# A change to a kernel

A Trainium2 kernel in raw Bass. Each change is traced through the code before it is run; then its result is given, and at the end why.

## The inputs

From the reference program:

~~~python
kernel_name = 'mk_dlrm_tower_d1_rec_r8_baf3f6'
~~~

The reference program's inputs, by name, type and shape:

~~~text
dense_ctx: float32 [512, 16]
ids: int32 [512, 39]
tbl_0: float32 [125000, 16]
tbl_1: float32 [1250, 16]
tbl_2: float32 [125000, 16]
tbl_3: float32 [125000, 16]
tbl_4: float32 [1000, 16]
tbl_5: float32 [1000, 16]
tbl_6: float32 [1000, 16]
tbl_7: float32 [12500, 16]
tbl_8: float32 [125000, 16]
tbl_9: float32 [125000, 16]
tbl_10: float32 [125000, 16]
tbl_11: float32 [1000, 16]
tbl_12: float32 [1250, 16]
tbl_13: float32 [12500, 16]
tbl_14: float32 [125000, 16]
tbl_15: float32 [125000, 16]
tbl_16: float32 [1000, 16]
tbl_17: float32 [1250, 16]
tbl_18: float32 [12500, 16]
tbl_19: float32 [1250, 16]
tbl_20: float32 [1250, 16]
tbl_21: float32 [1250, 16]
tbl_22: float32 [12500, 16]
tbl_23: float32 [125000, 16]
tbl_24: float32 [12500, 16]
tbl_25: float32 [12500, 16]
tbl_26: float32 [1000, 16]
tbl_27: float32 [1250, 16]
tbl_28: float32 [1000, 16]
tbl_29: float32 [12500, 16]
tbl_30: float32 [1000, 16]
tbl_31: float32 [1000, 16]
tbl_32: float32 [125000, 16]
tbl_33: float32 [125000, 16]
tbl_34: float32 [1000, 16]
tbl_35: float32 [1250, 16]
tbl_36: float32 [125000, 16]
tbl_37: float32 [12500, 16]
tbl_38: float32 [12500, 16]
W_top1: float32 [272, 512]
b_top1: float32 [512]
W_top2: float32 [512, 256]
b_top2: float32 [256]
W_top3: float32 [256, 1]
L0_rec_W0: float32 [128, 1521]
L0_rec_W1: float32 [128, 4992]
~~~

## The kernel

This version passes the check below. Parts that the changes do not touch are left out, as marked.

~~~python
from contextlib import ExitStack
import numpy as np
import concourse.bass as bass
from concourse import mybir
F32 = mybir.dt.float32
F32R = mybir.dt.float32r
I32 = mybir.dt.int32
ALU = mybir.AluOpType
ACT = mybir.ActivationFunctionType
P = 128
B, F, D, H = 512, 39, 16, 128
M1, M2, DENSE = 512, 256, 16
TILES = B // P
CB = 512 // D
COLS = P // CB
NG, GB = 4, 8
GF = F + 1
CHUNKS = 6
LEFT = F * (F + 1) // 2 - CHUNKS * P
STEPS = 4
SLOTS = COLS * STEPS
SPLIT = 2 * F
PARTS = 3
PF = F // PARTS
LAST = STEPS - 1
LROWS = 96
def base_fields():
    extra = list(range(LEFT, LEFT + P - 3 * F))
    return [p % 32 for p in range(96)] + [32 + (p % 7) for p in range(21)] + extra
def pair_tables():
    base = base_fields()
# ... lines 32 to 48 left out
            v = came[v]
    left = {v: sorted(out[v] - {v})[0] for v in range(LEFT)}
    rest = {v: sorted(out[v] - ({left[v]} if v in left else set())) for v in range(F)}
    partner = [[rest[base[p]].pop(0) for p in range(P)] for _ in range(CHUNKS)]
    return partner, left
def t_uses(first):
    uses = ([] if first else [("xT", -1)]) + [("eT", q) for q in range(4)] + [("base", 0)]
    for c in range(COLS):
        if c > 0:
            uses.append(("xT", c - 1))
        if c + 1 < COLS:
            uses.append(("base", c + 1))
        if c == 1 and not first:
            uses.append(("zT", 0))
        uses.append(("tr", c))
    return uses
T_FIRST, T_LATER, T_END = t_uses(True), t_uses(False), [("xT", -1), ("zT", 0)]
def count(tile, per_tile, k):
    return k if tile is None else tile * per_tile + (per_tile + k)
def t_count(tile, use, end=False):
    if tile is None:
        return T_FIRST.index(use) + 1
    return tile * len(T_LATER) + (len(T_FIRST) + (T_END if end else T_LATER).index(use) + 1)
def build(nc, ids, dense_t, sel, ident, ones_col, w0a, w0b, w1, wt1, wt2, wt3, b1, b2, tables, out):
    ctx = ExitStack()
    with ctx:
        def sb(name, shape, dt=F32):
            return ctx.enter_context(nc.sbuf_tensor(name, shape, dt))
        def ps(name, shape):
            return ctx.enter_context(nc.psum_tensor(name, shape, F32))
        def sem(name):
            return ctx.enter_context(nc.semaphore(name))
# ... lines 81 to 83 left out
        emb_split = sb("emb_split", [P, SPLIT, D])
        embT = sb("embT", [SPLIT, P, D], F32R)
        sel_r = sb("sel_r", [SPLIT, (CHUNKS + 2) * P], F32R)
        ident_sb = sb("ident_sb", [P, P])
# ... lines 88 to 117 left out
        sel_sb = prod[0:SPLIT, 2, :, :].rearrange("p a n -> p (a n)")
        h1 = prod[:, 0:2, :, :].rearrange("p s a n -> p (s a) n")
        h2 = prod[:, 2, :, :]
        sel_ps = [ps(f"sel_ps{i}", [P, 2, 512]) for i in range(2)]
        x1_ps = ps("x1_ps", [P, 512])
        t_ps = ps("t_ps", [P, 512])
        g_ps = ps("g_ps", [P, 512])
        z_ps = ps("z_ps", [P, 512])
        ids_in = sem("ids_in")
        consts_in = sem("consts_in")
        w1_in = sem("w1_in")
        tower_in = sem("tower_in")
        idx_ready = sem("idx_ready")
        look_up_begun = sem("look_up_begun")
# ... lines 132 to 136 left out
        w1_hi_done = sem("w1_hi_done")
        w1_lo_done = sem("w1_lo_done")
        diag_zero = sem("diag_zero")
        diag_ready = sem("diag_ready")
        emb_hi_done = sem("emb_hi_done")
        emb_lo_done = sem("emb_lo_done")
        t_full = sem("t_full")
        xT_hi_done = sem("xT_hi_done")
        t_free = sem("t_free")
        sel_done = sem("sel_done")
        mult_done = sem("mult_done")
        hi_done = sem("hi_done")
        lo_done = sem("lo_done")
        main_done = sem("main_done")
        x1_taken = sem("x1_taken")
        diag_in = [sem(f"diag_in{i}") for i in range(2)]
        g_done = sem("g_done")
        g_hi_done = sem("g_hi_done")
        g_taken = sem("g_taken")
        z_done = sem("z_done")
        z_part_done = sem("z_part_done")
        z_sum_done = sem("z_sum_done")
# ... lines 159 to 168 left out
        def _(sp):
# ... lines 170 to 173 left out
            sp.dma_start(w0b_sb, w0b).then_inc(consts_in, 16)
            sp.dma_start(ident_sb[:, :], ident).then_inc(consts_in, 16)
            sp.dma_start(ones_sb[:, :], ones_col).then_inc(consts_in, 16)
            for p in range(PARTS):
# ... lines 178 to 188 left out
            def diagonals(tile):
                for c in range(COLS):
                    sp.wait_ge(t_free, t_count(tile, ("tr", c)))
                    for g in range(GB):
                        rows = slice(g * D, (g + 1) * D)
                        sp.dma_start(e_diag[c % 2][rows, :, :, g, 0:F].bitcast(F32),
                                     e_rows[rows, :, :].rearrange("p n (s f) -> p n s f", s=2),
                                     ).then_inc(diag_in[c % 2], 16)
            diagonals(None)
            with sp.Fori(0, TILES - 1) as u:
# ... lines 199 to 203 left out
        def _(pool):
            pool.wait_ge(ids_in, 16)
            def look_up(tile):
                first = 0 if tile is None else (tile + 1) * F
                for p in range(PARTS):
                    if tile is not None:
                        pool.wait_ge(emb_lo_done, tile * PARTS + (p + 1))
                    nc.gpsimd.tensor_copy(idx[:, p * PF:(p + 1) * PF],
                                          ids_sb[:, bass.ds(first + p * PF, PF)]).then_inc(idx_ready, 1)
                    pool.wait_ge(idx_ready, count(tile, PARTS, p + 1))
                    pool.sem_inc(look_up_begun, 1)
                    for f in range(p * PF, (p + 1) * PF):
# ... lines 216 to 223 left out
        def _(pe):
            def selector(c):
                return sel_r[:, c * P:(c + 1) * P]
            def column(c):
                return embT[:, c * CB:(c + 1) * CB, :].rearrange("p b d -> p (b d)")
            def t_turn(tile, use, end=False):
                if tile is not None or use != T_FIRST[0]:
                    pe.wait_ge(t_free, count_before(tile, use, end))
            def count_before(tile, use, end):
                if tile is None:
                    return T_FIRST.index(use)
                return tile * len(T_LATER) + (len(T_FIRST) + (T_END if end else T_LATER).index(use))
            def transpose_emb(tile, q):
                t_turn(tile, ("eT", q))
                if q == 0:
                    pe.wait_ge(emb_lo_done, count(tile, PARTS, PARTS))
                for k in range(4):
                    mm = nc.tensor.transpose(t_ps[0:SPLIT, k * P:(k + 1) * P], emb_split[:, :, 4 * q + k],
                                             ident_sb[:, :])
                mm.then_inc(t_full, 1)
            def base_rows(tile, c):
                t_turn(tile, ("base", c))
                nc.tensor.matmul(t_ps[:, :], selector(0), column(c), start=True, stop=True).then_inc(t_full, 1)
            def emb_rows(tile, c):
                t_turn(tile, ("tr", c))
                for g in range(NG):
                    b0 = c * CB + g * GB
                    mm = nc.tensor.transpose(
                        t_ps[:, g * SPLIT:(g + 1) * SPLIT],
                        embT[:, b0:b0 + GB, :].rearrange("p b d -> p (b d)").bitcast(F32),
                        ident_sb[0:SPLIT, 0:SPLIT])
                mm.then_inc(t_full, 1)
            def transpose_x1(tile, c, end=False):
                t_turn(tile, ("xT", c), end)
                pe.wait_ge(x1_taken, count(tile, COLS, c + 1))
                for g in range(NG):
                    mm = nc.tensor.transpose(t_ps[:, g * P:(g + 1) * P], x1_sb[:, g * P:(g + 1) * P],
                                             ident_sb[:, :])
                mm.then_inc(t_full, 1)
            def partners(tile, n):
                c, s = divmod(n, STEPS)
                if tile is not None or n >= 2:
                    pe.wait_ge(mult_done, count(tile, SLOTS, n - 1))
                if n == 0:
                    pe.wait_ge(t_free, t_count(tile, ("eT", 3)))
                    if tile is None:
                        pe.wait_ge(sel_ready, 1)
                if s < LAST:
                    for a in range(2):
                        mm = nc.tensor.matmul(sel_ps[s % 2][:, a, :], selector(1 + 2 * s + a), column(c),
                                              start=True, stop=True)
                else:
                    mm = nc.tensor.matmul(sel_ps[s % 2][0:LROWS, 0, :], selector(1 + CHUNKS)[:, 0:LROWS],
                                          column(c), start=True, stop=True)
                mm.then_inc(sel_done, 1)
            def main(tile, n):
                c, s = divmod(n, STEPS)
                if tile is None and n == 0:
                    pe.wait_ge(w0_ready, 1)
                if s == 0 and (tile is not None or c > 0):
                    pe.wait_ge(x1_taken, count(tile, COLS, c))
                pe.wait_ge(lo_done, count(tile, SLOTS, n + 1))
                if s < LAST:
                    for a in range(2):
                        k = 2 * s + a
                        hi, lo = prod_hi[:, s, a, :], prod_lo[:, s, a, :]
                        nc.tensor.matmul(x1_ps[:, :], w0_hi[:, k, :], hi, start=(k == 0), stop=False)
                        nc.tensor.matmul(x1_ps[:, :], w0_hi[:, k, :], lo, start=False, stop=False)
                        mm = nc.tensor.matmul(x1_ps[:, :], w0_lo[:, k, :], hi, start=False, stop=False)
                else:
                    mm = nc.tensor.matmul(x1_ps[:, :], w0_hi[0:LROWS, CHUNKS, :], prod_hi[0:LROWS, s, 0, :],
                                          start=False, stop=True)
                mm.then_inc(main_done, 1)
            def gram(tile, c, g, end=False):
                if g == 0:
                    pe.wait_ge(t_free, t_count(tile, ("xT", c), end))
                    if c < 0:
                        pe.wait_ge(diag_in[1], tile * (2 * 16 * GB) + 2 * 16 * GB)
                    else:
                        pe.wait_ge(diag_in[c % 2], count(tile, 2 * 16 * GB, 16 * GB * (c // 2 + 1)))
                if tile is not None or c > 0 or g > 0:
                    pe.wait_ge(g_taken, count(tile, SLOTS, NG * c + g))
                o = g_ps[:, 0:GB * GF]
                e_hi = e_diag[c % 2][:, g, 0, :, :].rearrange("p b f -> p (b f)")
                e_lo = e_diag[c % 2][:, g, 1, :, :].rearrange("p b f -> p (b f)")
                nc.tensor.matmul(o, x1T_hi[:, g, :], e_hi, start=True, stop=False)
                nc.tensor.matmul(o, x1T_hi[:, g, :], e_lo, start=False, stop=False)
                nc.tensor.matmul(o, x1T_lo[:, g, :], e_hi, start=False, stop=True).then_inc(g_done, 1)
            def layer2(tile, j0, j1):
                if j0 == 0:
                    pe.wait_ge(g_taken, count(tile, SLOTS, 0))
                for j in range(j0, j1):
                    w = w1_hl[:, j, :, :].rearrange("p s h -> p (s h)")
                    nc.tensor.matmul(z_ps[:, 0:2 * H], gram_hi[:, j, :], w, start=(j == 0), stop=False)
                    mm = nc.tensor.matmul(z_ps[:, 0:2 * H], gram_lo[:, j, :], w, start=False,
                                          stop=(j == F - 1))
                if j1 == F:
                    mm.then_inc(z_done, 1)
            def transpose_z2(tile, end=False):
                t_turn(tile, ("zT", 0), end)
                pe.wait_ge(z_sum_done, tile + 1)
                nc.tensor.transpose(t_ps[:, 0:P], z2_rows[:, :], ident_sb[:, :]).then_inc(t_full, 1)
            def do_tile(tile):
                later = tile is not None
                if later:
                    transpose_x1(tile, -1)
                    gram(tile, -1, 0)
                    gram(tile, -1, 1)
                transpose_emb(tile, 0)
                if later:
                    gram(tile, -1, 2)
                transpose_emb(tile, 1)
                if later:
                    gram(tile, -1, 3)
                transpose_emb(tile, 2)
                transpose_emb(tile, 3)
                partners(tile, 0)
                base_rows(tile, 0)
                partners(tile, 1)
                if later:
                    layer2(tile, 0, 15)
                for n in range(SLOTS):
                    c, s = divmod(n, STEPS)
                    if s == 3 and c > 0:
                        gram(tile, c - 1, 2)
                    if n + 2 < SLOTS:
                        partners(tile, n + 2)
                    main(tile, n)
                    if c == 0 and later:
                        layer2(tile, 15 + 6 * s, 15 + 6 * (s + 1))
                    if s == 0 and c > 0:
                        transpose_x1(tile, c - 1)
                    if s == 1:
                        if c > 0:
                            gram(tile, c - 1, 0)
                        if c + 1 < COLS:
                            base_rows(tile, c + 1)
                        if c == 1 and later:
                            transpose_z2(tile)
                    if s == 2:
                        if c > 0:
                            gram(tile, c - 1, 1)
                        emb_rows(tile, c)
                    if s == 3 and c > 0:
                        gram(tile, c - 1, 3)
            pe.wait_ge(consts_in, 80)
            do_tile(None)
            pe.wait_ge(w1_lo_done, PARTS)
            with pe.Fori(0, TILES - 1) as u:
                do_tile(u)
            end = TILES - 1
            transpose_x1(end, -1, True)
            for g in range(NG):
                gram(end, -1, g, True)
            layer2(end, 0, F)
            transpose_z2(end, True)
            pe.wait_ge(tower_in, 7 * 16)
            pe.wait_ge(t_free, t_count(end, ("zT", 0), True))
            for m in range(M1 // P):
                o = sel_ps[m // 2][:, m % 2, :]
                cols = slice(m * P, (m + 1) * P)
                nc.tensor.matmul(o, wt1_sb[:, 0, cols], z1T[:, :], start=True, stop=False)
                nc.tensor.matmul(o, wt1_sb[:, 1, cols], z2T[:, :], start=False, stop=False)
                nc.tensor.matmul(o, wt1d_sb[:, cols], denseT[:, :], start=False, stop=True).then_inc(h1_ps_done, 1)
            for m in range(M2 // P):
                o = [x1_ps, g_ps][m]
                for k in range(M1 // P):
                    pe.wait_ge(h1_done, k + 1)
                    mm = nc.tensor.matmul(o[:, :], wt2_sb[:, k, m * P:(m + 1) * P], h1[:, k, :],
                                          start=(k == 0), stop=(k == M1 // P - 1))
                mm.then_inc(h2_ps_done, 1)
            for k in range(M2 // P):
                pe.wait_ge(h2_done, k + 1)
                mm = nc.tensor.matmul(t_ps[0:1, :], wt3_sb[:, k:k + 1], h2[:, k, :],
                                      start=(k == 0), stop=(k == M2 // P - 1))
            mm.then_inc(y_ps_done, 1)
        @block.scalar
        def _(act):
            def copy(o, i):
                return nc.scalar.activation(o, i, ACT.Copy)
            def split_emb(tile):
                for p in range(PARTS):
                    act.wait_ge(looked_up[p], count(tile, 16 * PF, 16 * PF))
                    fields = slice(p * PF, (p + 1) * PF)
                    copy(emb_split[:, fields, :].bitcast(F32R),
                         emb[:, p * PF * D:(p + 1) * PF * D].rearrange("p (f d) -> p f d", d=D),
                         ).then_inc(emb_hi_done, 1)
            def take_embT(tile, q):
                act.wait_ge(t_full, t_count(tile, ("eT", q)))
                copy(embT[:, :, 4 * q:4 * q + 4].rearrange("p b d -> p d b"),
                     t_ps[0:SPLIT, :].rearrange("p (d b) -> p d b", d=4)).then_inc(t_free, 1)
            def take_base(tile, c):
                act.wait_ge(t_full, t_count(tile, ("base", c)))
                if tile is not None or c >= 2:
                    act.wait_ge(mult_done, count(tile, SLOTS, STEPS * (c - 1)))
                copy(base_sb[:, c % 2, :], t_ps[:, :]).then_inc(t_free, 1)
            def take_emb_rows(tile, c):
                act.wait_ge(t_full, t_count(tile, ("tr", c)))
                if tile is not None or c > 0:
                    if c % 2:
                        act.wait_ge(diag_in[0], count(tile, 2 * 16 * GB, 16 * GB * (c // 2 + 1)))
                    else:
                        act.wait_ge(diag_in[1], count(tile, 2 * 16 * GB, 16 * GB * (c // 2)))
                copy(e_rows[:, :, :].rearrange("p n f -> p (n f)"), t_ps[:, 0:NG * SPLIT]).then_inc(t_free, 1)
            def take_x1T(tile, c, end=False):
                act.wait_ge(t_full, t_count(tile, ("xT", c), end))
                copy(x1T_hi[:, :, :].rearrange("p n h -> p (n h)"), t_ps[:, :]).then_inc(xT_hi_done, 1)
            def products_hi(tile, n):
                s = n % STEPS
                act.wait_ge(mult_done, count(tile, SLOTS, n + 1))
                if tile is not None or n >= STEPS:
                    act.wait_ge(main_done, count(tile, SLOTS, n - STEPS + 1))
                if s < LAST:
                    copy(prod_hi[:, s, :, :], prod[:, s, :, :]).then_inc(hi_done, 1)
                else:
                    copy(prod_hi[0:LROWS, s, 0, :], prod[0:LROWS, s, 0, :]).then_inc(hi_done, 1)
            def take_x1(tile, c):
                act.wait_ge(main_done, count(tile, SLOTS, STEPS * (c + 1)))
                copy(x1_sb[:, :], x1_ps[:, :]).then_inc(x1_taken, 1)
            def take_gram(tile, c, g):
                act.wait_ge(g_done, count(tile, SLOTS, NG * c + g + 1))
                if tile is not None and c == 0 and g == 0:
                    act.wait_ge(z_done, tile + 1)
                    act.wait_ge(z1_done, tile + 1)
                b0 = (c % COLS) * CB + g * GB
                copy(gram_hi[:, :, b0:b0 + GB].rearrange("p j b -> p b j"),
                     g_ps[:, 0:GB * GF].rearrange("p (b j) -> p b j", b=GB)).then_inc(g_hi_done, 1)
            def take_z2(tile):
                act.wait_ge(z_done, tile + 1)
                copy(z2_part[:, :], z_ps[:, H:2 * H]).then_inc(z_part_done, 1)
            def do_tile(tile):
                later = tile is not None
                if later:
                    take_x1T(tile, -1)
                    take_gram(tile, -1, 0)
                    take_gram(tile, -1, 1)
                split_emb(tile)
                take_embT(tile, 0)
                if later:
                    take_gram(tile, -1, 2)
                take_embT(tile, 1)
                if later:
                    take_gram(tile, -1, 3)
                take_embT(tile, 2)
                take_embT(tile, 3)
                take_base(tile, 0)
                products_hi(tile, 0)
                for n in range(SLOTS):
                    c, s = divmod(n, STEPS)
                    if s == 3 and c > 0:
                        take_gram(tile, c - 1, 2)
                    if n + 1 < SLOTS:
                        products_hi(tile, n + 1)
                    if s == 0 and c > 0:
                        take_x1T(tile, c - 1)
                    if s == 0 and c == 1 and later:
                        take_z2(tile)
                    if s == 1:
                        if c > 0:
                            take_gram(tile, c - 1, 0)
                        if c + 1 < COLS:
                            take_base(tile, c + 1)
                    if s == 2:
                        if c > 0:
                            take_gram(tile, c - 1, 1)
                        take_emb_rows(tile, c)
                    if s == 3:
                        take_x1(tile, c)
                        if c > 0:
                            take_gram(tile, c - 1, 3)
            act.wait_ge(w0_sum, 1)
            copy(w0_hi[:, :, :].rearrange("p k h -> p (k h)"), w0a_sb).then_inc(w0_hi_done, 1)
            for p in range(PARTS):
                act.wait_ge(w1_in, 16 * (p + 1))
                copy(w1_hl[:, p * PF:(p + 1) * PF, 0, :], w1_raw[:, :, :]).then_inc(w1_hi_done, 1)
            do_tile(None)
            with act.Fori(0, TILES - 1) as u:
                do_tile(u)
            end = TILES - 1
            take_x1T(end, -1, True)
            for g in range(NG):
                take_gram(end, -1, g)
            take_z2(end)
            act.wait_ge(tower_in, 7 * 16)
            for m in range(M1 // P):
                act.wait_ge(h1_ps_done, m + 1)
                nc.scalar.activation(h1[:, m, :], sel_ps[m // 2][:, m % 2, :], ACT.Relu,
                                     bias=b1_sb[:, m:m + 1]).then_inc(h1_done, 1)
            for m in range(M2 // P):
                act.wait_ge(h2_ps_done, m + 1)
                nc.scalar.activation(h2[:, m, :], [x1_ps, g_ps][m][:, :], ACT.Relu,
                                     bias=b2_sb[:, m:m + 1]).then_inc(h2_done, 1)
            act.wait_ge(y_ps_done, 1)
            copy(y_sb[:, :], t_ps[0:1, :]).then_inc(y_done, 1)
        @block.vector
        def _(dve):
            def subtract(o, whole, hi):
                return nc.vector.tensor_tensor(o, whole, hi, ALU.subtract)
            def split_emb(tile):
                for p in range(PARTS):
                    dve.wait_ge(emb_hi_done, count(tile, PARTS, p + 1))
                    subtract(emb_split[:, F + p * PF:F + (p + 1) * PF, :],
                             emb[:, p * PF * D:(p + 1) * PF * D].rearrange("p (f d) -> p f d", d=D),
                             emb_split[:, p * PF:(p + 1) * PF, :]).then_inc(emb_lo_done, 1)
            def multiply(tile, n):
                c, s = divmod(n, STEPS)
                dve.wait_ge(sel_done, count(tile, SLOTS, n + 1))
                if s == 0:
                    dve.wait_ge(t_free, t_count(tile, ("base", c)))
                if tile is not None or n >= STEPS:
                    dve.wait_ge(hi_done, count(tile, SLOTS, n - STEPS + 1))
                if s < LAST:
                    base = base_sb[:, c % 2, :].unsqueeze(1).to_broadcast([P, 2, 512])
                    nc.vector.tensor_tensor(prod[:, s, :, :], sel_ps[s % 2][:, :, :], base,
                                            ALU.mult).then_inc(mult_done, 1)
                else:
                    nc.vector.tensor_tensor(prod[0:LROWS, s, 0, :], sel_ps[s % 2][0:LROWS, 0, :],
                                            base_sb[0:LROWS, c % 2, :], ALU.mult).then_inc(mult_done, 1)
            def products_lo(tile, n):
                s = n % STEPS
                dve.wait_ge(hi_done, count(tile, SLOTS, n + 1))
                if tile is not None or n >= STEPS:
                    dve.wait_ge(main_done, count(tile, SLOTS, n - STEPS + 1))
                if s < LAST:
                    subtract(prod_lo[:, s, :, :], prod[:, s, :, :],
                             prod_hi[:, s, :, :].bitcast(F32)).then_inc(lo_done, 1)
                else:
                    subtract(prod_hi[32:64, s, 0, :], prod[32:64, s, 0, :],
                             prod_hi[32:64, s, 0, :].bitcast(F32)).then_inc(lo_done, 1)
            def take_x1T(tile, c):
                dve.wait_ge(xT_hi_done, count(tile, COLS, c + 1))
                subtract(x1T_lo[:, :, :].rearrange("p n h -> p (n h)"), t_ps[:, :],
                         x1T_hi[:, :, :].rearrange("p n h -> p (n h)").bitcast(F32)).then_inc(t_free, 1)
            def take_gram(tile, c, g):
                dve.wait_ge(g_hi_done, count(tile, SLOTS, NG * c + g + 1))
                b0 = (c % COLS) * CB + g * GB
                subtract(gram_lo[:, :, b0:b0 + GB].rearrange("p j b -> p b j"),
                         g_ps[:, 0:GB * GF].rearrange("p (b j) -> p b j", b=GB),
                         gram_hi[:, :, b0:b0 + GB].rearrange("p j b -> p b j").bitcast(F32),
                         ).then_inc(g_taken, 1)
            def sum_z2(tile):
                dve.wait_ge(z_part_done, tile + 1)
                nc.vector.tensor_tensor(z2_rows[:, :], z_ps[:, 0:H], z2_part[:, :],
                                        ALU.add).then_inc(z_sum_done, 1)
            def take_z1(tile):
                dve.wait_ge(g_taken, count(tile, SLOTS, 0))
                nc.vector.tensor_tensor(z1T[:, bass.ds(tile * P, P)], gram_hi[:, F, :].bitcast(F32),
                                        gram_lo[:, F, :].bitcast(F32), ALU.add).then_inc(z1_done, 1)
            def take_z2T(tile, end=False):
                dve.wait_ge(t_full, t_count(tile, ("zT", 0), end))
                nc.vector.tensor_copy(z2T[:, bass.ds(tile * P, P)], t_ps[:, 0:P]).then_inc(t_free, 1)
            def do_tile(tile):
                later = tile is not None
                if later:
                    take_x1T(tile, -1)
                    take_gram(tile, -1, 0)
                    take_gram(tile, -1, 1)
                split_emb(tile)
                if later:
                    take_gram(tile, -1, 2)
                    take_gram(tile, -1, 3)
                multiply(tile, 0)
                multiply(tile, 1)
                products_lo(tile, 0)
                for n in range(SLOTS):
                    c, s = divmod(n, STEPS)
                    if s == 3 and c > 0:
                        take_gram(tile, c - 1, 2)
                    if n + 2 < SLOTS:
                        multiply(tile, n + 2)
                    if n + 1 < SLOTS:
                        products_lo(tile, n + 1)
                    if s == 0 and c > 0:
                        take_x1T(tile, c - 1)
                    if s == 0 and c == 1 and later:
                        sum_z2(tile)
                        take_z1(tile)
                    if s == 1:
                        if c > 0:
                            take_gram(tile, c - 1, 0)
                        if c == 1 and later:
                            take_z2T(tile)
                    if s == 2 and c > 0:
                        take_gram(tile, c - 1, 1)
                    if s == 3 and c > 0:
                        take_gram(tile, c - 1, 3)
            for i in range(2):
                nc.vector.memset(e_diag[i][:, :, :, :, :].bitcast(F32), 0.0).then_inc(diag_zero, 1)
            dve.wait_ge(consts_in, 80)
            nc.vector.tensor_copy(sel_r[:, :], sel_sb).then_inc(sel_ready, 1)
            nc.vector.tensor_tensor(w0a_sb, w0a_sb, w0b_sb, ALU.add).then_inc(w0_sum, 1)
# ... lines 615 to 627 left out
                subtract(w1_hl[:, p * PF:(p + 1) * PF, 1, :], w1_raw[:, :, :],
                         w1_hl[:, p * PF:(p + 1) * PF, 0, :].bitcast(F32)).then_inc(w1_lo_done, 1)
            do_tile(None)
            with dve.Fori(0, TILES - 1) as u:
                do_tile(u)
            end = TILES - 1
            take_x1T(end, -1)
            for g in range(NG):
                take_gram(end, -1, g)
            take_z1(end)
            sum_z2(end)
            take_z2T(end, True)
def kernel(**inputs):
# ... lines 641 to 643 left out
    base = base_fields()
# ... lines 645 to 681 left out
    aps = {n: nc.dram_tensor(f"{n}_dram", a.shape, mybir.dt.from_np(a.dtype), kind="ExternalInput").ap()
           for n, a in arrays.items()}
    out = nc.dram_tensor("y_dram", (1, B), F32, kind="ExternalOutput").ap()
# ... lines 685 to 689 left out
~~~

## The check

Each version is built for the chip and then run in the instruction-level simulator with its race detector on. The run must end, and the outputs must be finite and agree with the reference within bounds. A version can fail by a data race, a semaphore race, a deadlock, NaN or inf, wrong values, a read of memory that it has not written, or a refusal by the build. The simulator fills memory that was never written with NaN and refuses most reads of bytes that still belong to an earlier tile.

## Change 1, to the kernel above

~~~diff
--- before.py
+++ after.py
@@ -52,7 +52,7 @@
     partner = [[rest[base[p]].pop(0) for p in range(P)] for _ in range(CHUNKS)]
     return partner, left
 def t_uses(first):
-    uses = ([] if first else [("xT", -1)]) + [("eT", q) for q in range(4)] + [("base", 0)]
+    uses = [("base", 0)] + ([] if first else [("xT", -1)])
     for c in range(COLS):
         if c > 0:
             uses.append(("xT", c - 1))
@@ -121,8 +121,8 @@
         sel_ps = [ps(f"sel_ps{i}", [P, 2, 512]) for i in range(2)]
         x1_ps = ps("x1_ps", [P, 512])
         t_ps = ps("t_ps", [P, 512])
-        g_ps = ps("g_ps", [P, 512])
-        z_ps = ps("z_ps", [P, 512])
+        gz_ps = [ps(f"gz_ps{i}", [P, 512]) for i in range(2)]
+        z_ps = gz_ps[1]
         ids_in = sem("ids_in")
         consts_in = sem("consts_in")
         w1_in = sem("w1_in")
@@ -140,6 +140,8 @@
         diag_ready = sem("diag_ready")
         emb_hi_done = sem("emb_hi_done")
         emb_lo_done = sem("emb_lo_done")
+        emb_turned = sem("emb_turned")
+        embT_done = sem("embT_done")
         t_full = sem("t_full")
         xT_hi_done = sem("xT_hi_done")
         t_free = sem("t_free")
@@ -234,13 +236,14 @@
                     return T_FIRST.index(use)
                 return tile * len(T_LATER) + (len(T_FIRST) + (T_END if end else T_LATER).index(use))
             def transpose_emb(tile, q):
-                t_turn(tile, ("eT", q))
                 if q == 0:
                     pe.wait_ge(emb_lo_done, count(tile, PARTS, PARTS))
-                for k in range(4):
-                    mm = nc.tensor.transpose(t_ps[0:SPLIT, k * P:(k + 1) * P], emb_split[:, :, 4 * q + k],
-                                             ident_sb[:, :])
-                mm.then_inc(t_full, 1)
+                if tile is not None:
+                    pe.wait_ge(mult_done, count(tile, SLOTS, q - 1))
+                for k in range(8):
+                    mm = nc.tensor.transpose(sel_ps[q][0:SPLIT, k // 4, (k % 4) * P:(k % 4 + 1) * P],
+                                             emb_split[:, :, 8 * q + k], ident_sb[:, :])
+                mm.then_inc(emb_turned, 1)
             def base_rows(tile, c):
                 t_turn(tile, ("base", c))
                 nc.tensor.matmul(t_ps[:, :], selector(0), column(c), start=True, stop=True).then_inc(t_full, 1)
@@ -262,10 +265,10 @@
                 mm.then_inc(t_full, 1)
             def partners(tile, n):
                 c, s = divmod(n, STEPS)
-                if tile is not None or n >= 2:
+                if n >= 2:
                     pe.wait_ge(mult_done, count(tile, SLOTS, n - 1))
                 if n == 0:
-                    pe.wait_ge(t_free, t_count(tile, ("eT", 3)))
+                    pe.wait_ge(embT_done, count(tile, 2, 2))
                     if tile is None:
                         pe.wait_ge(sel_ready, 1)
                 if s < LAST:
@@ -296,14 +299,19 @@
                 mm.then_inc(main_done, 1)
             def gram(tile, c, g, end=False):
                 if g == 0:
-                    pe.wait_ge(t_free, t_count(tile, ("xT", c), end))
+                    if c == -2:
+                        pe.wait_ge(t_free, t_count_of_column_2(tile))
+                    else:
+                        pe.wait_ge(t_free, t_count(tile, ("xT", c), end))
                     if c < 0:
-                        pe.wait_ge(diag_in[1], tile * (2 * 16 * GB) + 2 * 16 * GB)
+                        pe.wait_ge(diag_in[c % 2], tile * (2 * 16 * GB) + 2 * 16 * GB)
                     else:
                         pe.wait_ge(diag_in[c % 2], count(tile, 2 * 16 * GB, 16 * GB * (c // 2 + 1)))
-                if tile is not None or c > 0 or g > 0:
-                    pe.wait_ge(g_taken, count(tile, SLOTS, NG * c + g))
-                o = g_ps[:, 0:GB * GF]
+                if tile is not None or c > 0 or g > 1:
+                    pe.wait_ge(g_taken, count(tile, SLOTS, NG * c + g - 1))
+                if tile is not None and (c, g) == (0, 1):
+                    pe.wait_ge(z_sum_done, tile + 1)
+                o = gz_ps[g % 2][:, 0:GB * GF]
                 e_hi = e_diag[c % 2][:, g, 0, :, :].rearrange("p b f -> p (b f)")
                 e_lo = e_diag[c % 2][:, g, 1, :, :].rearrange("p b f -> p (b f)")
                 nc.tensor.matmul(o, x1T_hi[:, g, :], e_hi, start=True, stop=False)
@@ -319,52 +327,64 @@
                                           stop=(j == F - 1))
                 if j1 == F:
                     mm.then_inc(z_done, 1)
+            def t_count_of_column_2(tile):
+                return tile * len(T_LATER) + (T_FIRST.index(("xT", 2)) + 1)
             def transpose_z2(tile, end=False):
                 t_turn(tile, ("zT", 0), end)
                 pe.wait_ge(z_sum_done, tile + 1)
                 nc.tensor.transpose(t_ps[:, 0:P], z2_rows[:, :], ident_sb[:, :]).then_inc(t_full, 1)
             def do_tile(tile):
                 later = tile is not None
+                transpose_emb(tile, 0)
+                if later:
+                    gram(tile, -2, 0)
+                transpose_emb(tile, 1)
+                if later:
+                    gram(tile, -2, 1)
+                    main(tile, -2)
+                    gram(tile, -2, 2)
+                    main(tile, -1)
+                base_rows(tile, 0)
+                partners(tile, 0)
+                if later:
+                    gram(tile, -2, 3)
+                partners(tile, 1)
                 if later:
                     transpose_x1(tile, -1)
-                    gram(tile, -1, 0)
-                    gram(tile, -1, 1)
-                transpose_emb(tile, 0)
-                if later:
-                    gram(tile, -1, 2)
-                transpose_emb(tile, 1)
-                if later:
-                    gram(tile, -1, 3)
-                transpose_emb(tile, 2)
-                transpose_emb(tile, 3)
-                partners(tile, 0)
-                base_rows(tile, 0)
-                partners(tile, 1)
-                if later:
-                    layer2(tile, 0, 15)
-                for n in range(SLOTS):
+                for n in range(SLOTS - 2):
                     c, s = divmod(n, STEPS)
-                    if s == 3 and c > 0:
-                        gram(tile, c - 1, 2)
-                    if n + 2 < SLOTS:
-                        partners(tile, n + 2)
+                    partners(tile, n + 2)
                     main(tile, n)
                     if c == 0 and later:
-                        layer2(tile, 15 + 6 * s, 15 + 6 * (s + 1))
+                        if s < 2:
+                            if s == 1:
+                                base_rows(tile, 1)
+                            gram(tile, -1, 2 * s)
+                            gram(tile, -1, 2 * s + 1)
+                        if s == 2:
+                            emb_rows(tile, 0)
+                            layer2(tile, 0, F // 3)
+                        if s == 3:
+                            layer2(tile, F // 3, 2 * F // 3)
+                        continue
                     if s == 0 and c > 0:
                         transpose_x1(tile, c - 1)
+                        if c == 1 and later:
+                            layer2(tile, 2 * F // 3, F)
                     if s == 1:
-                        if c > 0:
-                            gram(tile, c - 1, 0)
                         if c + 1 < COLS:
                             base_rows(tile, c + 1)
+                        else:
+                            emb_rows(tile, c)
                         if c == 1 and later:
                             transpose_z2(tile)
                     if s == 2:
                         if c > 0:
+                            gram(tile, c - 1, 0)
                             gram(tile, c - 1, 1)
                         emb_rows(tile, c)
                     if s == 3 and c > 0:
+                        gram(tile, c - 1, 2)
                         gram(tile, c - 1, 3)
             pe.wait_ge(consts_in, 80)
             do_tile(None)
@@ -372,6 +392,10 @@
             with pe.Fori(0, TILES - 1) as u:
                 do_tile(u)
             end = TILES - 1
+            for g in range(NG):
+                gram(end, -2, g, True)
+                if g in (1, 2):
+                    main(end, g - 3)
             transpose_x1(end, -1, True)
             for g in range(NG):
                 gram(end, -1, g, True)
@@ -386,7 +410,7 @@
                 nc.tensor.matmul(o, wt1_sb[:, 1, cols], z2T[:, :], start=False, stop=False)
                 nc.tensor.matmul(o, wt1d_sb[:, cols], denseT[:, :], start=False, stop=True).then_inc(h1_ps_done, 1)
             for m in range(M2 // P):
-                o = [x1_ps, g_ps][m]
+                o = [x1_ps, gz_ps[0]][m]
                 for k in range(M1 // P):
                     pe.wait_ge(h1_done, k + 1)
                     mm = nc.tensor.matmul(o[:, :], wt2_sb[:, k, m * P:(m + 1) * P], h1[:, k, :],
@@ -409,9 +433,9 @@
                          emb[:, p * PF * D:(p + 1) * PF * D].rearrange("p (f d) -> p f d", d=D),
                          ).then_inc(emb_hi_done, 1)
             def take_embT(tile, q):
-                act.wait_ge(t_full, t_count(tile, ("eT", q)))
-                copy(embT[:, :, 4 * q:4 * q + 4].rearrange("p b d -> p d b"),
-                     t_ps[0:SPLIT, :].rearrange("p (d b) -> p d b", d=4)).then_inc(t_free, 1)
+                act.wait_ge(emb_turned, count(tile, 2, q + 1))
+                copy(embT[:, :, 8 * q:8 * q + 8].rearrange("p b d -> p d b"),
+                     sel_ps[q][0:SPLIT, :, :].rearrange("p a (d b) -> p (a d) b", d=4)).then_inc(embT_done, 1)
             def take_base(tile, c):
                 act.wait_ge(t_full, t_count(tile, ("base", c)))
                 if tile is not None or c >= 2:
@@ -447,49 +471,56 @@
                     act.wait_ge(z1_done, tile + 1)
                 b0 = (c % COLS) * CB + g * GB
                 copy(gram_hi[:, :, b0:b0 + GB].rearrange("p j b -> p b j"),
-                     g_ps[:, 0:GB * GF].rearrange("p (b j) -> p b j", b=GB)).then_inc(g_hi_done, 1)
+                     gz_ps[g % 2][:, 0:GB * GF].rearrange("p (b j) -> p b j", b=GB)).then_inc(g_hi_done, 1)
             def take_z2(tile):
                 act.wait_ge(z_done, tile + 1)
                 copy(z2_part[:, :], z_ps[:, H:2 * H]).then_inc(z_part_done, 1)
             def do_tile(tile):
                 later = tile is not None
+                split_emb(tile)
+                if later:
+                    products_hi(tile, -1)
+                take_embT(tile, 0)
+                if later:
+                    take_gram(tile, -2, 0)
+                take_embT(tile, 1)
+                if later:
+                    take_gram(tile, -2, 1)
+                    take_gram(tile, -2, 2)
+                take_base(tile, 0)
+                if later:
+                    take_x1(tile, -1)
+                    take_gram(tile, -2, 3)
+                products_hi(tile, 0)
                 if later:
                     take_x1T(tile, -1)
-                    take_gram(tile, -1, 0)
-                    take_gram(tile, -1, 1)
-                split_emb(tile)
-                take_embT(tile, 0)
-                if later:
-                    take_gram(tile, -1, 2)
-                take_embT(tile, 1)
-                if later:
-                    take_gram(tile, -1, 3)
-                take_embT(tile, 2)
-                take_embT(tile, 3)
-                take_base(tile, 0)
-                products_hi(tile, 0)
-                for n in range(SLOTS):
+                for n in range(SLOTS - 2):
                     c, s = divmod(n, STEPS)
-                    if s == 3 and c > 0:
-                        take_gram(tile, c - 1, 2)
-                    if n + 1 < SLOTS:
-                        products_hi(tile, n + 1)
+                    products_hi(tile, n + 1)
+                    if c == 0 and later and s < 2:
+                        if s == 1:
+                            take_base(tile, 1)
+                        take_gram(tile, -1, 2 * s)
+                        take_gram(tile, -1, 2 * s + 1)
+                        continue
                     if s == 0 and c > 0:
                         take_x1T(tile, c - 1)
-                    if s == 0 and c == 1 and later:
-                        take_z2(tile)
+                        if c == 1 and later:
+                            take_z2(tile)
                     if s == 1:
+                        if c + 1 < COLS:
+                            take_base(tile, c + 1)
+                        else:
+                            take_emb_rows(tile, c)
+                    if s == 2:
                         if c > 0:
                             take_gram(tile, c - 1, 0)
-                        if c + 1 < COLS:
-                            take_base(tile, c + 1)
-                    if s == 2:
-                        if c > 0:
                             take_gram(tile, c - 1, 1)
                         take_emb_rows(tile, c)
                     if s == 3:
                         take_x1(tile, c)
                         if c > 0:
+                            take_gram(tile, c - 1, 2)
                             take_gram(tile, c - 1, 3)
             act.wait_ge(w0_sum, 1)
             copy(w0_hi[:, :, :].rearrange("p k h -> p (k h)"), w0a_sb).then_inc(w0_hi_done, 1)
@@ -500,6 +531,10 @@
             with act.Fori(0, TILES - 1) as u:
                 do_tile(u)
             end = TILES - 1
+            products_hi(end, -1)
+            for g in range(NG):
+                take_gram(end, -2, g)
+            take_x1(end, -1)
             take_x1T(end, -1, True)
             for g in range(NG):
                 take_gram(end, -1, g)
@@ -511,7 +546,7 @@
                                      bias=b1_sb[:, m:m + 1]).then_inc(h1_done, 1)
             for m in range(M2 // P):
                 act.wait_ge(h2_ps_done, m + 1)
-                nc.scalar.activation(h2[:, m, :], [x1_ps, g_ps][m][:, :], ACT.Relu,
+                nc.scalar.activation(h2[:, m, :], [x1_ps, gz_ps[0]][m][:, :], ACT.Relu,
                                      bias=b2_sb[:, m:m + 1]).then_inc(h2_done, 1)
             act.wait_ge(y_ps_done, 1)
             copy(y_sb[:, :], t_ps[0:1, :]).then_inc(y_done, 1)
@@ -558,7 +593,7 @@
                 dve.wait_ge(g_hi_done, count(tile, SLOTS, NG * c + g + 1))
                 b0 = (c % COLS) * CB + g * GB
                 subtract(gram_lo[:, :, b0:b0 + GB].rearrange("p j b -> p b j"),
-                         g_ps[:, 0:GB * GF].rearrange("p (b j) -> p b j", b=GB),
+                         gz_ps[g % 2][:, 0:GB * GF].rearrange("p (b j) -> p b j", b=GB),
                          gram_hi[:, :, b0:b0 + GB].rearrange("p j b -> p b j").bitcast(F32),
                          ).then_inc(g_taken, 1)
             def sum_z2(tile):
@@ -574,38 +609,38 @@
                 nc.vector.tensor_copy(z2T[:, bass.ds(tile * P, P)], t_ps[:, 0:P]).then_inc(t_free, 1)
             def do_tile(tile):
                 later = tile is not None
-                if later:
-                    take_x1T(tile, -1)
-                    take_gram(tile, -1, 0)
-                    take_gram(tile, -1, 1)
                 split_emb(tile)
                 if later:
-                    take_gram(tile, -1, 2)
-                    take_gram(tile, -1, 3)
+                    products_lo(tile, -1)
+                    take_gram(tile, -2, 0)
+                    take_gram(tile, -2, 1)
+                    take_gram(tile, -2, 2)
                 multiply(tile, 0)
                 multiply(tile, 1)
+                if later:
+                    take_gram(tile, -2, 3)
                 products_lo(tile, 0)
-                for n in range(SLOTS):
+                if later:
+                    take_x1T(tile, -1)
+                for n in range(SLOTS - 2):
                     c, s = divmod(n, STEPS)
+                    multiply(tile, n + 2)
+                    products_lo(tile, n + 1)
+                    if c == 0 and later and s < 2:
+                        take_gram(tile, -1, 2 * s)
+                        take_gram(tile, -1, 2 * s + 1)
+                    if s == 0 and c > 0:
+                        take_x1T(tile, c - 1)
+                        if c == 1 and later:
+                            sum_z2(tile)
+                            take_z1(tile)
+                    if s == 1 and c == 1 and later:
+                        take_z2T(tile)
+                    if s == 2 and c > 0:
+                        take_gram(tile, c - 1, 0)
+                        take_gram(tile, c - 1, 1)
                     if s == 3 and c > 0:
                         take_gram(tile, c - 1, 2)
-                    if n + 2 < SLOTS:
-                        multiply(tile, n + 2)
-                    if n + 1 < SLOTS:
-                        products_lo(tile, n + 1)
-                    if s == 0 and c > 0:
-                        take_x1T(tile, c - 1)
-                    if s == 0 and c == 1 and later:
-                        sum_z2(tile)
-                        take_z1(tile)
-                    if s == 1:
-                        if c > 0:
-                            take_gram(tile, c - 1, 0)
-                        if c == 1 and later:
-                            take_z2T(tile)
-                    if s == 2 and c > 0:
-                        take_gram(tile, c - 1, 1)
-                    if s == 3 and c > 0:
                         take_gram(tile, c - 1, 3)
             for i in range(2):
                 nc.vector.memset(e_diag[i][:, :, :, :, :].bitcast(F32), 0.0).then_inc(diag_zero, 1)
@@ -631,6 +666,9 @@
             with dve.Fori(0, TILES - 1) as u:
                 do_tile(u)
             end = TILES - 1
+            products_lo(end, -1)
+            for g in range(NG):
+                take_gram(end, -2, g)
             take_x1T(end, -1)
             for g in range(NG):
                 take_gram(end, -1, g)
~~~

### Trace

1. The hunks in order.
- `t_uses`: the four `("eT", q)` uses of `t_ps` go; `("base", 0)` becomes first, before `("xT", -1)`.
- PSUM: `g_ps` and `z_ps` become `gz_ps[0..1]`, with `z_ps = gz_ps[1]`.
- Semaphores `emb_turned` and `embT_done` are added.
- PE `transpose_emb`: two turns of eight transposes into `sel_ps[q]`. `partners`: waits on `embT_done` in place of `t_free` of `eT 3`; the `mult_done` wait is only for `n >= 2`.
- PE `gram`: column -2, alternating banks, `z_sum_done` wait for (0, 1). `do_tile` and tail: 14 loop trips, with mains -2 and -1 and grams of column -2 moved to the next tile; `base_rows(tile, 0)` moved before `partners(tile, 0)`.
- PE tail layer, ACT `take_embT`, `take_gram` and `do_tile`, tails: the same reordering.
- DVE `take_gram`, `do_tile`, tail: the same reordering.

2. Turns of `t_ps`. T_FIRST is base0, base1, tr0, xT0, base2, tr1, xT1, base3, tr2, xT2, tr3: 11 entries. T_LATER is base0, xT-1, base1, tr0, xT0, base2, zT, tr1, xT1, base3, tr2, xT2, tr3: 13 entries. PE issues base0 before the loop, base1 at n=1, tr0 at n=2, xT0 at n=4, base2 at n=5 (then zT), tr1 at n=6, xT1 at n=8, base3 at n=9, tr2 at n=10, xT2 at n=12, tr3 at n=13. Does `emb_rows` run twice for c=3? The loop stops at n=13, so s=2 of c=3 never comes. The lists agree.

3. `t_count_of_column_2(tile)` is `tile*13 + 10`. For u=0, xT2 of the first tile is its tenth turn: 10. For u=1, the count is 11 + 12 = 23 = 13 + 10. For the end, tile=3 gives 49. These agree.

4. PSUM space: `sel_ps` takes 2*2 banks, `x1_ps` 1, `t_ps` 1, `gz_ps` 2: 8 banks, the whole of PSUM as the Trainium skill's page on PSUM gives it. Each new transpose fills 128 fp32 columns of one bank, four per bank, with output partitions 0..77. That is legal. The view `"p a (d b) -> p (a d) b"` has strides 512 and 128 with d=4, so it merges, and index a*4+d equals k.

5. Reuse of `sel_ps` by the transposes. In a later tile q=0 waits `mult_done >= tile*16 + 15`, which is multiply 14 (s=2, `sel_ps[0]`); q=1 waits for 16, which is multiply 15 (`sel_ps[1]`). `partners(tile, 0)` waits `embT_done >= 2*(tile+1) + 2` in a later tile, and 2 in the first. Both halves are then read out. This closes for `partners`.

6. Is every reader of `embT` covered by that `embT_done` wait? The writer is ACT: `copy(embT[:, :, 8 * q:8 * q + 8]...).then_inc(embT_done, 1)`. The readers are `column(c)` in `base_rows` and `partners`, and `emb_rows`. The new PE order in the first tile is `transpose_emb(None, 0)`, `transpose_emb(None, 1)`, `base_rows(None, 0)`, `partners(None, 0)`. The only wait on `embT_done` stands in `partners`, behind `base_rows`.

7. Does `base_rows` wait by some other line? It calls `t_turn(tile, ("base", c))`, and `if tile is not None or use != T_FIRST[0]` is false, since T_FIRST[0] is now `("base", 0)`. So it waits for nothing. The PE waits before it are `consts_in >= 80` and, at q=0, `emb_lo_done >= 3`. Neither involves `take_embT`. ACT's copy waits on `emb_turned`, so for q=1 it cannot even begin until PE's last transpose completes, and the matmul `matmul(t_ps[:, :], selector(0), column(0), ...)` is next in PE's queue. It reads d = 8..15 of `embT` while ACT's write of them is unordered with it. The old order had `partners(tile, 0)` first, whose wait on `t_free` of `eT 3` covered `base_rows`.

8. `selector(0)` reads `sel_r`, written by DVE with `.then_inc(sel_ready, 1)`. The wait `sel_ready >= 1` also stands in `partners`. Is it covered through `emb_lo_done`? DVE writes `sel_r` before its `split_emb`, so three increments of `emb_lo_done` come after that copy in DVE's strict FIFO. Timing favours it, and only the `embT` access is taken as deciding.

9. Later tiles: does a gram chain supply the order? `base_rows(u, 0)` waits `t_free >= u*13 + 11`, the previous tile's last turn. `gram(u, -2, 2)` waits `g_taken >= u*16 + 9`, the take of gram (-2, 0). ACT issues `take_embT(0)` before that take, but `take_embT(1)` after it. Then `main(u, -1)` waits `lo_done >= u*16 + 16`, from DVE's `products_lo(-1)`, which needs ACT's `products_hi(-1)`, before both embT copies. So the second half stays unordered here as well.

10. Gram slots. `gram(u,-2,0)` waits `g_taken >= u*16 + 7`, and index i waits for i-1 takes, so its bank's previous gram i-2 is taken. `layer2` waits `u*16 + 16`, after gram (-1, 3) is taken, so `z_ps` on `gz_ps[1]` is free. Gram (0, 1) waits `z_sum_done >= u+1`, which follows ACT's part read through `z_part_done`. Closed.

11. `e_diag[0]` for column -2: `diag_in[0] >= u*256 + 256` covers column 2 of the tile before. The new tile's column-0 diagonals wait for tr0, which PE issues at n=2, after gram (-2, 3). `x1T_hi` is rewritten after `t_full` of xT-1, issued after gram (-2, 3). Closed.

12. Mains -2 and -1: `divmod` gives (-1, 2) and (-1, 3), waiting `lo_done` u*16+15 and u*16+16. DVE's loop reaches `products_lo(14)`, then `products_lo(-1)` follows `split_emb` in the next tile. `take_x1(-1)` waits `main_done >= u*16+16`, before `main(u, 0)` needs `x1_taken >= u*4+4`. No cycle shows up: of PE's work, DVE's takes of grams (-2, 0..2) need only what precedes `base_rows`, and ACT takes (-2, 2) before `take_base(0)`.

13. Forecast. The fault met first is in the first tile: `base_rows(None, 0)` reads `embT` with no wait on ACT's copies, on every schedule without order. The first-tile bytes may also be unwritten at that moment, which would show as an unwritten read or NaN, but the underlying fault is an unordered read and write of `embT`, and the race detector is on. A data race is the expected first report, with the unwritten read as second candidate.

Verdict before the run: it fails with a data race (chance of passing: 3 in 100).

### Result

The version read memory that it had not written, or went out of bounds.

~~~text
RuntimeError: Attempt to read data for sbuf tensor embT (id: 10) accessed memory that's partially uninitialized
~~~

## Trying a fix

Steps 6 and 7 found it: `embT (id: 10)` in the message is the tensor `column(0)` reads in `base_rows(None, 0)`, ahead of the `embT_done` wait in `partners`. The repair must put that wait, and the `sel_ready` one of step 8, before the first reader in every tile.

~~~diff
--- before.py
+++ after.py
@@ -247,4 +247,8 @@
             def base_rows(tile, c):
                 t_turn(tile, ("base", c))
+                if c == 0:
+                    pe.wait_ge(embT_done, count(tile, 2, 2))
+                    if tile is None:
+                        pe.wait_ge(sel_ready, 1)
                 nc.tensor.matmul(t_ps[:, :], selector(0), column(c), start=True, stop=True).then_inc(t_full, 1)
             def emb_rows(tile, c):
@@ -268,8 +272,4 @@
                 if n >= 2:
                     pe.wait_ge(mult_done, count(tile, SLOTS, n - 1))
-                if n == 0:
-                    pe.wait_ge(embT_done, count(tile, 2, 2))
-                    if tile is None:
-                        pe.wait_ge(sel_ready, 1)
                 if s < LAST:
                     for a in range(2):
~~~

Both waits now stand before `base_rows(tile, 0)`, and `partners(tile, 0)` follows it in the PE's order, so every reader of `embT` and `sel_r` is covered. ACT reaches `take_embT(tile, 1)` needing only both transposes and gram (-2, 0), all issued earlier by the PE, so no cycle arises. Counts stay 2 per tile. The remaining risk is a second fault in the reordered grams and mains, or at a left-out line; the printed orders and counts close. Chance of passing: 88 in 100.

The patched version passed the check.

The run confirms that with both waits ahead of the matmul in `base_rows(tile, 0)` the check passes; the patched version was not run on a chip. It cures the missing order in every tile and gives up only a start of that matmul before ACT's second copy. The `sel_ready` move was not tested alone. The try's "must put that wait, and the `sel_ready` one of step 8, before the first reader in every tile" asks too much of `sel_ready`: the patch waits on it in the first tile only, and there the DVE order and the earlier wait on `emb_lo_done` already put the copy first. The try's "stand before `base_rows(tile, 0)`" is also inexact: the waits stand inside `base_rows`, before its matmul. The waits could also stand in `do_tile`, before `base_rows(tile, 0)`. The forecast's "needing only both transposes and gram (-2, 0)" is false: ACT also passes `split_emb` and `products_hi(tile, -1)`.

## Why change 1 failed

The deciding rule is that a matmul needs a wait that covers another engine's writes of its operand. Before the change `("base", 0)` stood at index 4 of `T_FIRST`, so `t_turn` itself held `base_rows` until all four copies had been made. The change to `t_uses` removed that wait, and the new order of the calls put `base_rows` ahead of the one in `partners`. The Trainium skill's architecture page says that engines run in parallel and synchronize only through semaphores, so a chip could read stale `embT` too (not run).

The trace in hindsight. Steps 6 and 7 reached the cause. Step 13 forecast the wrong kind of failure: it ranked "an unordered read and write of `embT`" first and the unwritten read second. Step 7 already held the evidence against this: the q=1 copy cannot begin until PE's last transpose completes, and the matmul is next in PE's queue, in the first tile, where nothing has written d = 8..15 of `embT` before. Here the read comes before the first write of those bytes and meets unwritten bytes, which the check refuses by name.

Step 8 left `sel_r` on "Timing favours it", although the DVE order that it cites already puts the copy first. The patched version has an explicit wait on `sel_ready` before the matmul. The unordered access of later tiles in step 9 is absent there too.

To carry over. When a producer moves from a shared turn counter to its own semaphore, check that every reader of its buffer comes after a wait on the new one, or after another wait that orders it behind the write, the first use of the first tile included. If a matmul's read, as here, comes before the first write of its bytes, expect this simulator to report unwritten memory, even though the fault is a missing order.
